# A change to a kernel

A Trainium2 kernel in raw Bass. Each change is traced through the code before it is run; then its result is given, and at the end why.

## The inputs

From the reference program:

~~~python
kernel_name = 'mk_decoder_preln_d4_seqx_r4_a9b01e'
~~~

The reference program's inputs, by name, type and shape:

~~~text
x: float32 [16, 112, 256]
ctx_768: float32 [16, 375, 192]
mask_BxS2_bf1: bool [16, 375]
L0_attn_mu_x: float32 [256]
L0_attn_W_x1: float32 [160, 256]
L0_attn_W_x2: float32 [256, 160]
L0_attn_x_bias: float32 [5, 256]
L0_attn_W_r: float32 [128, 256]
L0_attn_W_k: float32 [128, 256]
L0_attn_W_v: float32 [256, 256]
L0_attn_W_g: float32 [256, 256]
L0_attn_A_w: float32 [64, 256]
L0_attn_B_w: float32 [128, 64]
L0_attn_b_w: float32 [128]
L0_attn_bonus: float32 [4, 32]
L0_attn_gn_weight: float32 [256]
L0_attn_gn_bias: float32 [256]
L0_attn_W_o: float32 [256, 256]
L0_xattn_Wq: float32 [256, 256]
L0_xattn_bq: float32 [256]
L0_xattn_Wk: float32 [192, 256]
L0_xattn_bk: float32 [256]
L0_xattn_Wv: float32 [192, 256]
L0_xattn_bv: float32 [256]
L0_xattn_Wo: float32 [256, 256]
L0_xattn_bo: float32 [256]
L0_ffn_router_w: float32 [256, 8]
L0_ffn_w1: float32 [256, 1024]
L0_ffn_b1: float32 [1024]
L0_ffn_w2: float32 [1024, 256]
L0_ffn_b2: float32 [256]
L1_attn_pre_norm_w: float32 [256]
L1_attn_in_proj_w: float32 [768, 256]
L1_attn_short_w: float32 [768, 1, 3]
L1_attn_short_b: float32 [768]
L1_attn_log_poles: float32 [256, 16, 1]
L1_attn_residues: float32 [256, 16]
L1_attn_D_skip: float32 [256]
L1_attn_out_proj_w: float32 [256, 256]
L1_attn_post_norm_w: float32 [256]
L1_attn_l1_w: float32 [672, 256]
L1_attn_l2_w: float32 [672, 256]
L1_attn_l3_w: float32 [256, 672]
L1_xattn_Wq: float32 [256, 512]
L1_xattn_Wk: float32 [192, 512]
L1_xattn_Wv: float32 [192, 512]
L1_xattn_Wo: float32 [512, 256]
L1_xattn_bo: float32 [256]
L1_ffn_W1: float32 [8, 256, 1024]
L1_ffn_b1: float32 [8, 1024]
L1_ffn_W2: float32 [8, 512, 256]
L1_ffn_b2: float32 [8, 256]
L1_ffn_Wr: float32 [256, 8]
L1_ffn_br: float32 [8]
L2_attn_qkv_w: float32 [768, 256]
L2_attn_qkv_b: float32 [768]
L2_attn_kn_g: float32 [16]
L2_attn_kn_b: float32 [16]
L2_attn_vn_g: float32 [16]
L2_attn_vn_b: float32 [16]
L2_attn_temperature: float32 [16, 1, 1]
L2_attn_attn_bias: float32 [16, 16, 16]
L2_attn_p1_w: float32 [256, 256]
L2_attn_p1_b: float32 [256]
L2_attn_p2_w: float32 [256, 256]
L2_attn_p2_b: float32 [256]
L2_xattn_Wq: float32 [256, 256]
L2_xattn_Wk: float32 [192, 256]
L2_xattn_Wv: float32 [192, 256]
L2_xattn_Wo: float32 [256, 256]
L2_ffn_w_gate: float32 [8, 256]
L2_ffn_W1: float32 [8, 256, 1024]
L2_ffn_b1: float32 [8, 1024]
L2_ffn_W2: float32 [8, 1024, 256]
L2_ffn_b2: float32 [8, 256]
L3_attn_Wq: float32 [256, 256]
L3_attn_bq: float32 [256]
L3_attn_Wk: float32 [256, 256]
L3_attn_bk: float32 [256]
L3_attn_Wv: float32 [256, 256]
L3_attn_bv: float32 [256]
L3_attn_Wo: float32 [256, 256]
L3_attn_bo: float32 [256]
L3_attn_head_mask: float32 [16]
L3_xattn_Wq: float32 [256, 256]
L3_xattn_bq: float32 [256]
L3_xattn_Wk: float32 [256, 192]
L3_xattn_bk: float32 [256]
L3_xattn_Wv: float32 [256, 192]
L3_xattn_bv: float32 [256]
L3_ffn_w_gate: float32 [256, 16]
L3_ffn_w_noise: float32 [256, 16]
L3_ffn_W1: float32 [16, 256, 512]
L3_ffn_b1: float32 [16, 512]
L3_ffn_W2: float32 [16, 512, 256]
L3_ffn_b2: float32 [16, 256]
~~~

## The kernel

This version passes the check below. Parts that the changes do not touch are left out, as marked.

~~~python
from contextlib import ExitStack
import numpy as np
import concourse.bass as bass
from concourse import mybir
F32 = mybir.dt.float32
U8 = mybir.dt.uint8
ACT = mybir.ActivationFunctionType
ALU = mybir.AluOpType
AX = mybir.AxisListType
T, B, D = 112, 16, 256
N = T * B
S2, CD = 375, 192
# ... lines 13 to 23 left out
class Signal:
    def __init__(self, sem, base=HEAD):
        self.sem, self.base = sem, base
    def at(self, n):
        return self.sem, self.base + n
    def advance(self, n):
        self.base += n
class Chain:
    def __init__(self, eng, signal):
        self.eng, self.counter, self.n, self.start = eng, signal, 0, 0
    def link(self, ins):
        ins.then_inc(self.counter.sem, 1)
        self.n += 1
        self.eng.wait_ge(*self.counter.at(self.start + self.n))
# ... lines 38 to 41 left out
        self.per, self.done = per, self.start + self.n
# ... lines 43 to 47 left out
    def close(self):
        self.counter.advance(self.start + self.n)
class Core:
    def __init__(self, nc, ctx):
        self.nc, self.signals, self.tiles = nc, {}, 0
        self.X = ctx.enter_context(nc.sbuf_tensor("X", [T, B * D], F32))
        self.XT = ctx.enter_context(nc.sbuf_tensor("XT", [KP, 2, N], F32))
        self.ident = ctx.enter_context(nc.sbuf_tensor("ident", [KP, KP], F32))
        self.ps = ctx.enter_context(nc.psum_tensor("ps", [KP, 8, 512], F32))
        self.spark, self.sparks = ctx.enter_context(nc.sbuf_tensor("spark", [1, 64], F32)), 0
        for name in SIGNALS:
            self.signals[name] = Signal(ctx.enter_context(nc.semaphore(name)))
        for name in FROM_ZERO:
            self.signals[name] = Signal(ctx.enter_context(nc.semaphore(name)), 0)
    def tile(self, ctx, name, shape, dtype=F32):
        self.tiles += 1
        return ctx.enter_context(self.nc.sbuf_tensor(f"{name}_{self.tiles}", shape, dtype))
    def __getitem__(self, name):
        return self.signals[name]
    def advance(self, **events):
        for name, n in events.items():
            self.signals[name].advance(n)
# ... lines 70 to 72 left out
    def x(self, b):
        return self.X[:, bass.ds(b * D, D)]
SIGNALS = ["vec_step", "act_step", "pool_step",
           "pack_in", "const_in", "ctx_in0", "ctx_in1", "exp_in0", "exp_in1", "toep_in0", "toep_in1",
           "x_in", "x_out", "stats_done", "rstd_done", "norm_done", "norm_tr", "norm_ev",
# ... lines 78 to 85 stand in the diff
           "pv_mm", "ot_ev", "wo_mm", "res_done", "mask_done", "job_mm", "job_out", "ri_done",
# ... lines 87 to 93 stand in the diff
    def view(field, parts=None):
        off, p, cols = layout[field]
        return tile[0:(parts or p), off:off + cols]
# ... lines 97 to 99 left out
def layer_norm(k, pack=None, keep=None, rms_w=None, source=None, plain=True, ahead=None,
               meanwhile=None):
    nc = k.nc
    src = source if source is not None else k.X
    with ExitStack() as ctx:
        sb = lambda n, s: k.tile(ctx, n, s, F32)
# ... lines 106 to 111 left out
        xn = sb("ln_xn", [T, 4, D])
# ... lines 113 to 117 left out
        with nc.Block(no_gpsimd_drain=True) as block:
            @block.sync
            def _(sp):
                if pack is not None:
                    tile, dram, total = pack
                    h = total // 2
                    sp.dma_start(tile[:, 0:h], dram[:, 0:h]).then_inc(k["pack_in"].sem, 16)
                    sp.dma_start(tile[:, h:total], dram[:, h:total]).then_inc(k["pack_in"].sem, 16)
                    if ahead is not None:
                        ahead(sp)
                    sp.wait_ge(*k["pack_in"].at(32))
# ... lines 129 to 177 left out
            def _(g):
                for n in range(4 if two_pows else 2):
                    cols = slice(n % 2 * HB, (n % 2 + 1) * HB)
                    out = rstd if n < 2 else both
                    g.wait_ge(*stats.at(n + 1))
                    g.tensor_tensor(out[:, cols], tmp[:, cols], half[:, cols], ALU.pow).then_inc(rdone.sem, 1)
                if meanwhile is not None:
                    meanwhile(g)
            @block.tensor
            def _(pe):
                with pe.Fori(0, B // 4) as i:
                    for u in range(4):
                        pe.wait_ge(*ndone.at(4 * i + u + 1))
                        pe.wait_ge(*nev.at(4 * i + u - 3))
                        for c in range(2):
                            last = pe.transpose(k.ps[0:KP, u, c * T:(c + 1) * T], xn[:, u, c * KP:(c + 1) * KP],
                                                k.ident[0:T, 0:T])
                        last.then_inc(ntr.sem, 1)
# ... lines 196 to 212 left out
        k.advance(pack_in=32 if pack is not None else 0, stats_done=4 if two_pows else 2,
                  rstd_done=4 if two_pows else 2, norm_done=B, norm_tr=B, norm_ev=B)
def feed_forward(k, name, dram, layout, experts, rows, hidden, gated, act_fn, gates=None, src=None):
    nc = k.nc
    src = k.XT if src is None else src
    ring = min(hidden, 4)
# ... lines 219 to 221 left out
    pairs = max(experts // 2, 1)
# ... lines 223 to 326 left out
        k.advance(up_mm=n * hidden, up_act=n * hidden, up_used=n * hidden if gated else 0, down_mm=n,
                  down_added=n * GB, exp_in0=16 * ((experts + 1) // 2), exp_in1=16 * (experts // 2))
def router(k, E, w, bias, gates, mode):
    nc = k.nc
    with ExitStack() as ctx:
        sb = lambda n, s: k.tile(ctx, n, s, F32)
# ... lines 333 to 341 left out
        n_g = 1 if mode == "topk_sum" else E
        g3 = gates[:, :].rearrange("p (e b) -> p b e", b=B)
        with nc.Block(no_gpsimd_drain=True) as block:
# ... lines 345 to 375 left out
            def _(v):
# ... lines 377 to 404 left out
                else:
# ... lines 406 to 411 left out
                    else:
                        ch.link(v.tensor_tensor(ex[:, :, :], ex[:, :, :],
                                                inv[:, :].unsqueeze(2).broadcast_to([T, B, E]), ALU.mult))
# ... lines 415 to 457 stand in the diff
    gates = k.tile(ctx, name + "_gates", [T, spec["experts"] * B], F32)
    layer_norm(k, pack=(tile, dram, lay["_total"]))
    if spec["mode"] == "fixed":
        fixed_gates(k, gates, p("b2"))
    else:
        E = lay["router"][2] // 2
# ... lines 464 to 466 left out
    elay, edram = packs[name + "_experts"]
    feed_forward(k, name, edram, elay, spec["experts"], KP, spec["hidden"], spec["gated"], spec["act"], gates)
def fixed_gates(k, gates, b2):
    nc = k.nc
    logits = [0.0, 100.0, 0.0, 0.0]
    E = len(logits)
    with ExitStack() as ctx:
        sb = lambda n, s: k.tile(ctx, n, s, F32)
        ex = sb("fg_ex", [T, E])
        sm = sb("fg_sum", [T, 1])
        gT = sb("fg_gT", [E, T])
        br = sb("fg_b", [T, D])
        with nc.Block(no_gpsimd_drain=True) as block:
# ... lines 480 to 499 left out
            def _(act):
                act.wait_ge(*k["gate_v"].at(1))
                act.activation(ex[:, :], ex[:, :], ACT.Exp).then_inc(k["gate_a"].sem, 1)
                act.wait_ge(*k["gt_tr"].at(1))
                act.activation(gT[:, :], k.ps[0:E, 4, 0:T], ACT.Copy).then_inc(k["gt_ev"].sem, 1)
            @block.tensor
            def _(pe):
                pe.wait_ge(*k["gate_v"].at(2))
                pe.transpose(k.ps[0:E, 4, 0:T], ex[:, :], k.ident[0:T, 0:T]).then_inc(k["gt_tr"].sem, 1)
                pe.wait_ge(*k["gt_ev"].at(1))
                pe.matmul(k.ps[0:T, 6, 0:D], gT[:, :], b2, start=True, stop=True).then_inc(k["gb_mm"].sem, 1)
        k.advance(gate_v=2, gate_a=1, gt_tr=1, gt_ev=1, gb_mm=1)
# ... lines 512 to 517 left out
KT = 128
PICKS = 2
def token_tiles(E):
    return (PICKS * N + E * (KT - 1)) // KT
# ... lines 522 to 531 stand in the diff
    with ExitStack() as ctx:
        sb = lambda n, sh: k.tile(ctx, n, sh, F32)
        earlier, ones = sb("earlier", [T, T]), sb("ones", [T, T])
        chosen, slot, hit = sb("chosen", [T, E, B]), sb("slot_f", [T, E, B]), sb("hit", [T, E, B])
        total, sums = sb("total", [T, E, B]), sb("sums", [T, 2, E, B])
# ... lines 537 to 548 stand in the diff
                g.wait_ge(*s["rg_const"].at(1))
                g.affine_select(out=earlier[:, :], in_=ones[:, :], compare_op=ALU.is_gt, fill=0.0, base=0,
                                pattern=[[1, T]], channel_multiplier=-1).then_inc(s["rg_const"].sem, 1)
            @block.tensor
            def _(pe):
                pe.wait_ge(*s["rg_const"].at(2))
                pe.wait_ge(*s["rg_chosen"].at(1))
                pe.matmul(k.ps[0:T, 0, 0:E * B], earlier[:, :], flat(chosen), start=True, stop=True)
                pe.matmul(k.ps[0:T, 1, 0:E * B], ones[:, :], flat(chosen), start=True, stop=True).then_inc(
                    s["rg_counted"].sem, 1)
            @block.vector
            def _(v):
                ch = Chain(v, s["vec_step"])
                v.tensor_scalar(flat(chosen), gates[:, :], 0.0, None, ALU.is_gt).then_inc(s["rg_chosen"].sem, 1)
                v.wait_ge(*s["rg_chosen"].at(1))
# ... lines 564 to 593 left out
                ch.link(v.tensor_scalar(pick[:, 0, :], pick[:, 0, :], none, None, ALU.add))
                ch.link(v.scalar_tensor_tensor(hit[:, :, :], slot[:, :, :], 1.0, chosen[:, :, :], ALU.add,
                                               ALU.mult))
# ... lines 597 to 603 stand in the diff
                    ch.link(v.tensor_tensor(hit[:, :, :], hit[:, :, :], g3, ALU.mult))
# ... lines 605 to 629 stand in the diff
    first_cols = 2 * wide
    assert layout["w1"] == (0, KP, first_cols) and wide == 1024 and NT % 2 == 1
    rest = total - first_cols
    o2, ob = (layout[f][0] - first_cols for f in ("w2", "b1"))
    with ExitStack() as ctx:
        sb = lambda n, sh: k.tile(ctx, name + "_" + n, sh, F32)
        xs, xT = sb("xs", [KT, 2, D]), sb("xsT", [KP, 2, 2, KT])
# ... lines 637 to 642 left out
        x_in, y_out = [s["rg_in0"], s["rg_in1"]], [s["rg_out0"], s["rg_out1"]]
        def expert(eng, t):
            return nc.values_load(route.expert[0:1, bass.ds(t, 1)], engines=[eng], min_val=0,
# ... lines 646 to 689 stand in the diff
                    pe.wait_ge(*x_in[u].at(8 * (t - u) + 16))
                    pe.wait_ge(*s["rg_xT"].at(t - 1))
                    for c in range(2):
                        last = pe.transpose(k.ps[:, 4 + u, c * KT:(c + 1) * KT], xs[:, u, c * KP:(c + 1) * KP],
                                            k.ident[:, :])
                    last.then_inc(s["rg_turned"].sem, 1)
                def first_product(t, u):
                    pe.wait_ge(*s["rg_xT"].at(t + 1))
                    pe.wait_ge(*w_in[u].at(8 * (t - u) + 16))
                    pe.wait_ge(*s["rg_hT"].at(t - 1))
# ... lines 700 to 705 left out
                        last.then_inc(s["rg_up"].sem, 1)
# ... lines 707 to 714 left out
                    last.then_inc(s["rg_down"].sem, 1)
# ... lines 716 to 726 left out
            def _(act):
# ... lines 728 to 731 left out
                        s["rg_xT"].sem, 1)
                def step(t, u):
# ... lines 734 to 736 left out
                    if gated:
                        act.wait_ge(*s["rg_hT"].at(t))
                    else:
                        act.wait_ge(*s["rg_down"].at(t - 1))
                    for m in range(hidden):
                        if m == 4:
                            act.wait_ge(*s["rg_up"].at(2 * t + 2))
# ... lines 744 to 746 left out
                    last.then_inc(s["rg_first" if gated else "rg_hT"].sem, 1)
                copy_tokens(0, 0)
                in_turn(act, step)
            @block.vector
# ... lines 751 to 757 stand in the diff
                        copy_y(t - 1, 1 - u)
                    if gated:
                        e = expert(mybir.EngineType.DVE, t)
                        v.wait_ge(*s["rg_first"].at(t + 1))
                        v.wait_ge(*s["rg_up"].at(2 * t + 2))
                        v.wait_ge(*s["rg_down"].at(t - 1))
                        for m in range(hidden):
                            last = v.scalar_tensor_tensor(hT[:, u, m, :], k.ps[:, 2 * u + 1, m * KT:(m + 1) * KT],
                                                          weights[:, bass.ds(e * rest + (ob + 4 + m), 1)],
                                                          first[:, m, :], ALU.add, ALU.mult)
# ... lines 768 to 803 stand in the diff
    tile, p = pack_tile(k, ctx, name + "_pack", lay)
    elay, edram = packs[name + "_experts"]
    elay = dict(elay, _experts=E)
    first_cols, total = elay["w1"][2], elay["_total"]
    rest = total - first_cols
    weights = k.tile(ctx, name + "_weights", [KP, E * rest])
    gates = k.tile(ctx, name + "_gates", [T, E * B])
    xn = k.tile(ctx, name + "_xn", [T, B * D])
    route = Routing(k, ctx, E)
    def load_experts(sp):
        for e in range(E):
# ... lines 815 to 831 stand in the diff
    tile, p = pack_tile(k, ctx, name + "_pack", lay)
    pack = {f: p(f) for f in lay if f != "_total"}
    C = H * dh // KP
# ... lines 835 to 837 left out
    R = max(dh, 32)
    E = R // dh
# ... lines 840 to 842 left out
    TURNS = B // 2
# ... lines 844 to 847 left out
    sb = lambda n, sh, d=F32: k.tile(ctx, name + "_" + n, sh, d)
    src = sb("src", [KP, 2, 2, S2])
    KT = sb("kT", [KP, 2, C, S2])
# ... lines 851 to 871 left out
                         .broadcast_to([T, B * S2])).then_inc(s["x_in"].sem, 16)
    def constants(g):
        ch = Chain(g, s["pool_step"])
# ... lines 875 to 885 left out
    k.advance(pool_step=constants.links)
    if W == 4:
        places = {(0, "a"): ("K", 0), (0, "b"): ("K", 1), (1, "a"): ("O", 0), (1, "b"): ("Q", 0),
                  (2, "b"): ("V", 0), (3, "a"): ("V", 1), (3, "b"): ("V", 2)}
    else:
        places = {(0, "a"): ("K", 0), (0, "b"): ("K", 1), (1, "a"): ("K", 2), (1, "b"): ("K", 3),
                  (2, "a"): ("O", 0), (2, "b"): ("Q", 0), (3, "a"): ("V", 0), (3, "b"): ("V", 1),
                  (3, "c"): ("V", 2)}
    by_vector = ("K", "Q", "V", "O")
    TURN, OUT = 2, 3
    order = list(places.values())
# ... lines 897 to 910 left out
        if (p, at) not in places:
# ... lines 912 to 938 left out
        def _(sp):
            for b in (2, 3):
                sp.wait_ge(*job_mm.at(prepared(b - 2, J_V)))
                load_context(sp, b, b % 2)
            with sp.Fori(2, TURNS) as i:
                for u in range(2):
                    sp.wait_ge(*job_mm.at(prepared(i * 2 + u - 2, J_V)))
                    load_context(sp, i * 2 + u, u)
# ... lines 947 to 1190 left out
    k.advance(sc_mm=units, sc_read=units if clamp else 0, max_done=units * HALVES, exp_done=units, ri_done=units,
              prob_done=units, pt_mm=units * KN, pt_ev_a=units * KN, pv_mm=units // E, ot_ev=B, job_mm=B * JN, job_out=B * JN,
              x_in=16 if mask else 0, mask_done=B if mask else 0, ctx_in0=TURNS * 16, ctx_in1=TURNS * 16,
              pool_step=1 if "bo" in pack else 0)
def self_attention(k, ctx, name, packs):
    nc, s = k.nc, k.signals
    lay, dram = packs[name]
    tile, p = pack_tile(k, ctx, name + "_pack", lay)
    wq, wk, wv, wo = (chunks(p(n), 2) for n in ("wq", "wk", "wv", "wo"))
    sb = lambda n, sh: k.tile(ctx, name + "_" + n, sh, F32)
    UH, U, TURNS = 8, 4, B // 2
    TURN, OUT = 2, 3
    xs = sb("xs", [KP, 2, 2, T])
    KT = sb("kT", [KP, 2, 2, T])
# ... lines 1205 to 1213 left out
        ch = Chain(g, s["pool_step"])
# ... lines 1215 to 1221 left out
    k.advance(pool_step=3)
# ... lines 1223 to 1394 left out
    k.advance(sc_mm=units, max_done=units, exp_done=units, ri_done=units, prob_done=units, pt_mm=2 * units,
              pt_ev_a=2 * units, pv_mm=B, ot_ev=B, job_mm=3 * B, job_out=3 * B, xs_copied=B, pool_step=1)
# ... lines 1397 to 1416 left out
        f.update(qs=parity_scale(dh))
# ... lines 1418 to 1426 left out
    f.update(bq=columns(w["bq"]), bk=columns(w["bk"]), bv=on_rows(w["bv"]), bo=on_rows(w["bo"]),
             hm=columns(np.repeat(w["head_mask"], 16)), qs=parity_scale(16))
    return {name: packed(f)}
def sub_l3_xattn(k, ctx, name, packs):
    nc = k.nc
    lay, dram = packs[name]
# ... lines 1433 to 1436 left out
    sb = lambda n, sh: k.tile(ctx, name + "_" + n, sh, F32)
# ... lines 1438 to 1443 left out
    k.advance(pool_step=1)
    qT = sb("qT", [KP, 2, 2, T])
    KT = sb("kT", [KP, 2, 2, S2])
# ... lines 1447 to 1451 left out
    TURNS = B // 2
    with nc.Block(no_gpsimd_drain=True) as block:
        @block.sync
        def _(sp):
            with sp.Fori(0, TURNS) as i:
                for u in range(2):
                    sp.wait_ge(*s["v_mm"].at((i * 2 + u - 1) * KN))
                    sp.dma_start(src[0:CR, u, :, :], k.aps["in_ctx"][bass.ds(i * 2 + u, 1), :, :, :]
                                 .rearrange("b p c n -> (b p) c n")).then_inc(ctx_in[u].sem, 16)
# ... lines 1461 to 1565 left out
    k.advance(lin_mm=B, qm_done=B, kt_mm=2 * B, kt_ev=2 * B, v_mm=B * KN, v_ev=B * KN, sc_mm=B, max_done=B,
              exp_done=B, pt_mm=B, pt_ev_a=B, pv_mm=B, res_done=B, ctx_in0=TURNS * 16, ctx_in1=TURNS * 16)
# ... lines 1568 to 1581 left out
        sb = lambda n, sh: k.tile(ctx, "po_" + n, sh, F32)
# ... lines 1583 to 1640 left out
        k.advance(norm_done=B, norm_tr=B, norm_ev=B, wo_mm=B, res_done=B)
def sub_l0_attn(k, ctx, name, packs):
    nc = k.nc
    lay, dram = packs[name]
# ... lines 1645 to 1647 left out
    outer = lambda n, sh: k.tile(ctx, name + "_" + n, sh, F32)
    V = outer("V", [T, B * D])
    GV = outer("G", [T, B * D])
    R, K, E = (outer(n, [KP, N]) for n in ("R", "K", "E"))
    with ExitStack() as mid:
        sb = lambda n, sh: k.tile(mid, name + "_" + n, sh, F32)
# ... lines 1654 to 1815 left out
                def store(n, dst, rows, cols, fn, **kw):
                    act.wait_ge(*prod.at(n + 1))
                    act.activation(dst, k.ps[rows, bank(n), 0:cols], fn, **kw).then_inc(done.sem, 1)
# ... lines 1819 to 1838 left out
        k.advance(p_a=10 * G, p_b=10 * G, p_c=first_job(G), p_d=first_job(G), p_e=2, p_f=2, p_g=2 * G - 2)
    O = V
    rwkv_matrix(k, name, p, R, K, E, V, O)
    with ExitStack() as mid:
        sb = lambda n, sh: k.tile(mid, name + "_" + n, sh, F32)
# ... lines 1844 to 1869 left out
            def _(act):
                act.wait_ge(*s["p_a"].at(1))
                act.activation(sq[:, :], O[:, :], ACT.Square).then_inc(s["p_b"].sem, 1)
                act.activation(GV[:, :], GV[:, :], ACT.Silu).then_inc(s["p_b"].sem, 1)
            @block.gpsimd
            def _(g):
                g.wait_ge(*s["p_a"].at(2))
                g.tensor_tensor(rstd[:, :], var[:, :], half[:, :], ALU.pow).then_inc(s["p_c"].sem, 1)
        k.advance(p_a=2, p_b=2, p_c=1)
# ... lines 1879 to 1884 left out
        sb = lambda n, sh: k.tile(ctx, name + "_" + n, sh, F32)
# ... lines 1886 to 2084 left out
                def store(g, b):
                    n = g * GB + b
                    act.wait_ge(*outs.at(n + 1))
                    act.activation(O[:, n * D:(n + 1) * D], k.ps[0:T, 6 + b % 2, 0:D], ACT.Copy).then_inc(copied.sem, 1)
# ... lines 2089 to 2169 left out
        k.advance(rw_zero=3, rw_rb=1, **{"rw_" + n: G for n in ("sums", "exps", "q", "masked", "k", "kk", "p", "diag",
                                                                "diag_ev", "tr", "ad")},
                  **{"rw_" + n: B for n in ("tm", "lev", "taken", "whole", "out", "copied")})
# ... lines 2173 to 2178 left out
    for rows in (64, 96):
# ... lines 2180 to 2201 left out
        def _(pe):
            with pe.Fori(0, G) as g:
                for c in range(C):
                    pe.wait_ge(*s["lin_act"].at(g * C + c - C + 1))
                    for kc in range(2):
                        last = pe.matmul(k.ps[:, c, 0:GT], w[:, kc, c * KP:(c + 1) * KP],
                                         k.XT[:, kc, bass.ds(g * GT, GT)], start=(kc == 0), stop=(kc == 1))
                    last.then_inc(s["lin_mm"].sem, 1)
        if meanwhile is not None:
            @block.vector
            def _(v):
                meanwhile(v)
        @block.scalar
        def _(act):
            k.table(act, fn)
            with act.Fori(0, G) as g:
                for c in range(C):
                    act.wait_ge(*s["lin_mm"].at(g * C + c + 1))
                    act.activation(dst[:, c, bass.ds(g * GT, GT)], k.ps[:, c, 0:GT], fn,
                                   bias=bias[:, c:c + 1] if bias is not None else 0.0).then_inc(
                                       s["lin_act"].sem, 1)
    k.advance(lin_mm=G * C, lin_act=G * C)
def backwards(ap):
    step, n = ap.ap[-1]
    return bass.AP(tensor=ap.tensor, offset=ap.offset + (n - 1) * step, ap=[*ap.ap[:-1], [-step, n]])
TQ = 64
# ... lines 2228 to 2230 left out
    lay, dram = packs[name]
    tile, p = pack_tile(k, ctx, name + "_pack", lay)
    outer = lambda n, sh: k.tile(ctx, name + "_" + n, sh, F32)
# ... lines 2234 to 2238 left out
        sb = lambda n, sh: k.tile(mid, name + "_" + n, sh, F32)
# ... lines 2240 to 2248 left out
            ib = lambda n, sh: k.tile(inner, name + "_" + n, sh, F32)
# ... lines 2250 to 2260 left out
                def _(sp):
                    sp.wait_ge(*rows_ready.at(2))
                    sp.dma_start(rows_dram[T:2 * T - 1, :], zero[0:T - 1, :]).then_inc(rows_out.sem, 16)
                    sp.dma_start(rows_dram[0:T, :], hT[:, :]).then_inc(rows_out.sem, 16)
                    sp.wait_ge(*rows_out.at(32))
                    load_toeplitz(sp, 0)
                    load_toeplitz(sp, 1)
# ... lines 2268 to 2368 left out
            ib = lambda n, sh: k.tile(inner, name + "_" + n, sh, F32)
# ... lines 2370 to 2375 left out
                def _(sp):
                    for q in range(2, NQ):
                        sp.wait_ge(*prod.at((q - 1) * per))
                        load_toeplitz(sp, q)
# ... lines 2380 to 2418 left out
                    v.memset(xq[:, :, :, :], 0.0).then_inc(s["vec_step"].sem, 1)
# ... lines 2420 to 2441 left out
    k.advance(pool_step=1)
# ... lines 2443 to 2457 left out
    lay, dram = packs[name]
    tile, p = pack_tile(k, ctx, name + "_pack", lay)
    sb = lambda n, sh: k.tile(ctx, name + "_" + n, sh, F32)
# ... lines 2461 to 2465 left out
    xs = sb("xs", [KP, 2, 2, T])
# ... lines 2467 to 2476 left out
        ch = Chain(v, s["vec_step"])
# ... lines 2478 to 2598 left out
def build_program(nc, aps, layouts, layers):
    with ExitStack() as ctx:
# ... lines 2601 to 2603 left out
        with nc.Block(no_gpsimd_drain=True) as block:
            names = list(SIGNALS)
            @block.gpsimd
            def _(g):
                g.memset(k.spark[:, :], 0.0)
            def raise_all(eng, part):
                for name in names[part::4]:
                    eng.sem_inc(k[name].sem, HEAD)
            @block.vector
            def _(v):
                raise_all(v, 0)
            @block.scalar
            def _(act):
                raise_all(act, 1)
            @block.tensor
            def _(pe):
                raise_all(pe, 2)
# ... lines 2621 to 2629 stand in the diff
            def _(v):
                v.memset(routed_zeros[:, :], 0.0).then_inc(k["vec_step"].sem, 1)
                v.wait_ge(*k["vec_step"].at(1))
# ... lines 2633 to 2641 stand in the diff
                             aps["in_x"].rearrange("b t d -> t b d")).then_inc(k["x_in"].sem, 16)
                sp.wait_ge(*k["x_in"].at(16))
            @block.gpsimd
            def _(g):
                g.memset(k.ident[:, :], 0.0).then_inc(k["pool_step"].sem, 1)
                g.wait_ge(*k["pool_step"].at(1))
                g.affine_select(out=k.ident[:, :], in_=k.ident[:, :], compare_op=ALU.not_equal, fill=1.0, base=0,
                                pattern=[[-1, KP]], channel_multiplier=1).then_inc(k["pool_step"].sem, 1)
                g.wait_ge(*k["pool_step"].at(2))
# ... lines 2651 to 2661 left out
        with nc.Block(no_gpsimd_drain=True) as block:
            @block.sync
            def _(sp):
# ... lines 2665 to 2671 stand in the diff
    return v.reshape(-1, rows).T
def on_rows(v, parts=KP):
    return np.broadcast_to(v.reshape(1, -1), (parts, v.size))
# ... lines 2675 to 2683 left out
def host_ffn(name, a):
    w = {key[len(name) + 1:]: v for key, v in a.items() if key.startswith(name + "_")}
    if name == "L0_ffn":
        small = dict(router=by_rows(w["router_w"]), b2=w["b2"][None])
        experts = [dict(w1=by_rows(w["w1"]), w2=by_rows(w["w2"]), b1=columns(w["b1"]))]
    elif name == "L1_ffn":
        small = dict(router=by_rows(w["Wr"]), router_b=w["br"][:, None], b2=w["b2"])
        experts = [dict(w1=by_rows(w["W1"][e]), w2=by_rows(w["W2"][e]), b1=columns(w["b1"][e])) for e in range(8)]
    elif name == "L2_ffn":
        small = dict(router=by_rows(w["w_gate"].T), b2=w["b2"])
        experts = [dict(w1=by_rows(w["W1"][e]), w2=by_rows(w["W2"][e]), b1=columns(w["b1"][e])) for e in range(8)]
    else:
        small = dict(b2=w["b2"][:4])
# ... lines 2697 to 2702 stand in the diff
def lay_out(inputs, layers):
    a = {n: np.asarray(v) for n, v in inputs.items()}
# ... lines 2705 to 2732 left out
~~~

## The check

Each version is built for the chip and then run in the instruction-level simulator with its race detector on. The run must end, and the outputs must be finite and agree with the reference within bounds. A version can fail by a data race, a semaphore race, a deadlock, NaN or inf, wrong values, a read of memory that it has not written, or a refusal by the build. The simulator fills memory that was never written with NaN and refuses most reads of bytes that still belong to an earlier tile.

## Change 1, to the kernel above

~~~diff
--- before.py
+++ after.py
@@ -78,8 +78,8 @@
            "up_mm", "up_act", "up_used", "down_mm", "down_added",
            "lin_mm", "lin_act", "lin_vec",
            "rt_mm", "rt_ev", "rt_tr", "rt_lg", "gate_v", "gate_a", "gs_copied", "gt_tr", "gt_ev", "gb_mm", "gb_added",
-           "rows_zeroed", "rg_const", "rg_chosen", "rg_counted", "rg_placed", "rg_in0", "rg_in1", "rg_out0",
-           "rg_out1", "rg_turned", "rg_xT", "rg_up", "rg_w0", "rg_w1", "rg_first", "rg_hT", "rg_down", "rg_y",
+           "rows_zeroed", "rg_const", "rg_chosen", "rg_counted", "rg_hot", "rg_listed", "rg_put",
+           "rg_turned", "rg_xT", "rg_up", "rg_w0", "rg_w1", "rg_first", "rg_hT", "rg_down", "rg_y", "rg_got0", "rg_got1",
            "rg_added",
            "v_padded", "ones_row", "kt_mm", "kt_ev", "v_mm", "v_ev", "qm_done", "ctx_used", "xs_copied",
            "sc_mm", "sc_read", "max_done", "exp_done", "prob_done", "pt_mm", "pt_ev_a",
@@ -87,7 +87,7 @@
            "rw_sums", "rw_exps", "rw_q", "rw_masked", "rw_k", "rw_kk", "rw_p", "rw_diag", "rw_diag_ev", "rw_tr",
            "rw_ad", "rw_tm", "rw_lev", "rw_taken", "rw_whole", "rw_out", "rw_copied", "rw_zero", "rw_rb",
            "p_a", "p_b", "p_c", "p_d", "p_e", "p_f", "p_g", "p_h", "p_i", "p_j", "p_k", "p_l"]
-FROM_ZERO = ["rg_put", "rg_got0", "rg_got1", "rg_got2", "rg_got3"]
+FROM_ZERO = ["rg_in0", "rg_in1", "rg_out0", "rg_out1"]
 def pack_tile(k, ctx, name, layout):
     total = layout["_total"]
     tile = k.tile(ctx, name, [KP, total], F32)
@@ -415,43 +415,104 @@
                         ch.link(v.tensor_reduce(gates[:, :], ex[:, :, :], AX.X, ALU.add))
                 ch.close()
         k.advance(rt_mm=G, rt_ev=G, rt_tr=G, rt_lg=G, gate_v=1, gate_a=1)
-def add_second_biases(k, gates, n_g, b2, meanwhile=None):
+def add_second_biases(k, gates, n_g, b2, route=None, consts=None):
     g3 = gates[:, :].rearrange("p (e b) -> p b e", b=B)
+    s = k.signals
     with ExitStack() as ctx:
         gs = k.tile(ctx, "gates_in_order", [T, B, n_g], F32)
         gT = k.tile(ctx, "gates_turned", [n_g, B, T], F32)
+        if route is not None:
+            picks, part = PICKS * B, PICKS * B // 4
+            most = route.tiles + 2
+            sb = lambda n, sh: k.tile(ctx, n, sh, F32)
+            past, rest, place = sb("past", [T, picks, most]), sb("rest", [T, picks]), sb("place", [T, picks, KT])
+            owned = sb("owned", [T, picks, 2, most - 1])
+            chosen = route.pick[:, :, :].rearrange("p n b -> p (n b)")
+            marks, ranks, ids = consts
+            along = lambda ap, n: ap.unsqueeze(2).broadcast_to([T, ap.shape[1], n])
         with k.nc.Block(no_gpsimd_drain=True) as block:
-            if meanwhile is not None:
-                block.gpsimd(meanwhile)
             @block.tensor
             def _(pe):
-                pe.wait_ge(*k["gs_copied"].at(1))
+                def biases(i):
+                    b = 2 * i
+                    pe.wait_ge(*s["gt_ev"].at(b // 4 + 1))
+                    pe.wait_ge(*s["gb_added"].at(i - 1))
+                    for j in range(2):
+                        last = pe.matmul(k.ps[0:T, 4 + i % 2, j * D:(j + 1) * D], gT[:, b + j, :], b2, start=True,
+                                         stop=True)
+                    last.then_inc(s["gb_mm"].sem, 1)
+                def list_rows(c):
+                    pe.wait_ge(*s["rg_hot"].at(c + 1))
+                    for n in range(c * part, (c + 1) * part):
+                        last = pe.matmul(k.ps[0:KT, 6, 0:2 * (most - 1)], place[:, n, :],
+                                         owned[:, n, :, :].rearrange("p w q -> p (w q)"), start=(n == 0),
+                                         stop=(n == picks - 1))
+                    last.then_inc(s["rg_listed"].sem, 1)
+                pe.wait_ge(*s["gs_copied"].at(1))
                 for q in range(B // 4):
                     for j in range(4):
                         last = pe.transpose(k.ps[0:n_g, q, j * T:(j + 1) * T], gs[:, 4 * q + j, :],
                                             k.ident[0:T, 0:T])
-                    last.then_inc(k["gt_tr"].sem, 1)
-                for b in range(0, B, 2):
-                    pe.wait_ge(*k["gt_ev"].at(b // 4 + 1))
-                    pe.wait_ge(*k["gb_added"].at(b // 2 - 1))
-                    for j in range(2):
-                        last = pe.matmul(k.ps[0:T, 4 + b // 2 % 2, j * D:(j + 1) * D], gT[:, b + j, :], b2,
-                                         start=True, stop=True)
-                    last.then_inc(k["gb_mm"].sem, 1)
+                    last.then_inc(s["gt_tr"].sem, 1)
+                for i in range(4):
+                    biases(i)
+                for c in range(4):
+                    if route is not None:
+                        list_rows(c)
+                    if c < 2:
+                        biases(4 + 2 * c)
+                        biases(5 + 2 * c)
             @block.scalar
             def _(act):
                 for q in range(B // 4):
-                    act.wait_ge(*k["gt_tr"].at(q + 1))
+                    act.wait_ge(*s["gt_tr"].at(q + 1))
                     act.activation(gT[:, 4 * q:4 * q + 4, :], chunks(k.ps[0:n_g, q, 0:4 * T], 4),
-                                   ACT.Copy).then_inc(k["gt_ev"].sem, 1)
+                                   ACT.Copy).then_inc(s["gt_ev"].sem, 1)
             @block.vector
             def _(v):
-                v.tensor_copy(gs[:, :, :], g3).then_inc(k["gs_copied"].sem, 1)
-                for b in range(0, B, 2):
-                    v.wait_ge(*k["gb_mm"].at(b // 2 + 1))
-                    v.tensor_tensor(k.X[:, b * D:(b + 2) * D], k.ps[0:T, 4 + b // 2 % 2, 0:2 * D],
-                                    k.X[:, b * D:(b + 2) * D], ALU.add).then_inc(k["gb_added"].sem, 1)
-        k.advance(gs_copied=1, gt_tr=B // 4, gt_ev=B // 4, gb_mm=B // 2, gb_added=B // 2)
+                ch = Chain(v, s["vec_step"])
+                def add(i):
+                    b = 2 * i
+                    v.wait_ge(*s["gb_mm"].at(i + 1))
+                    v.tensor_tensor(k.X[:, b * D:(b + 2) * D], k.ps[0:T, 4 + i % 2, 0:2 * D],
+                                    k.X[:, b * D:(b + 2) * D], ALU.add).then_inc(s["gb_added"].sem, 1)
+                def own_tiles():
+                    ch.link(v.tensor_tensor(past[:, :, :], along(chosen, most),
+                                            marks.unsqueeze(1).broadcast_to([T, picks, most]), ALU.is_ge))
+                    ch.link(v.tensor_reduce(rest[:, :], past[:, :, :], AX.X, ALU.add))
+                    ch.link(v.tensor_scalar(rest[:, :], rest[:, :], -float(KT), float(KT), ALU.mult, ALU.add))
+                    ch.link(v.tensor_tensor(rest[:, :], rest[:, :], chosen, ALU.add))
+                    ch.link(v.tensor_tensor(past[:, :, 0:most - 1], past[:, :, 0:most - 1], past[:, :, 1:most],
+                                            ALU.subtract))
+                def own_rows():
+                    for w in range(2):
+                        last = v.tensor_tensor(owned[:, :, w, :], past[:, :, 0:most - 1],
+                                               along(ids[:, w * picks:(w + 1) * picks], most - 1), ALU.mult)
+                    ch.link(last)
+                def places(c):
+                    at = slice(c * part, (c + 1) * part)
+                    v.tensor_tensor(place[:, at, :], along(rest[:, at], KT),
+                                    ranks.unsqueeze(1).broadcast_to([T, part, KT]), ALU.is_equal).then_inc(
+                                        s["rg_hot"].sem, 1)
+                v.tensor_copy(gs[:, :, :], g3).then_inc(s["gs_copied"].sem, 1)
+                if route is None:
+                    for i in range(B // 2):
+                        add(i)
+                else:
+                    own_tiles()
+                    add(0)
+                    add(1)
+                    own_rows()
+                    for c in range(4):
+                        places(c)
+                        if c < 3:
+                            add(2 + 2 * c)
+                            add(3 + 2 * c)
+                    v.wait_ge(*s["rg_listed"].at(4))
+                    v.tensor_copy(route.rows[:, :, :].rearrange("p w q -> p (w q)"), k.ps[0:KT, 6, 0:2 * (most - 1)])
+                ch.close()
+        k.advance(gs_copied=1, gt_tr=B // 4, gt_ev=B // 4, gb_mm=B // 2, gb_added=B // 2,
+                  rg_hot=4 if route is not None else 0, rg_listed=4 if route is not None else 0)
 def sub_ffn(k, ctx, name, packs, spec):
     lay, dram = packs[name]
     tile, p = pack_tile(k, ctx, name + "_pack", lay)
@@ -522,10 +583,11 @@
 class Routing:
     def __init__(self, k, ctx, E):
         self.tiles = token_tiles(E)
-        self.slot = k.tile(ctx, "slot", [T, PICKS, B], mybir.dt.int32)
+        self.pick = k.tile(ctx, "pick", [T, PICKS, B], F32)
+        self.rows = k.tile(ctx, "rows", [KT, 2, self.tiles + 1], mybir.dt.int32)
         self.weight = k.tile(ctx, "weight", [T, PICKS, B], F32)
         self.expert = k.tile(ctx, "expert", [1, self.tiles + 2], mybir.dt.int32)
-def place_tokens(k, route, gates, E, steps, turns):
+def place_tokens(k, route, xn, gates, E, steps, turns):
     nc, s = k.nc, k.signals
     most = N // KT
     none = float((route.tiles + 1) * KT)
@@ -537,12 +599,17 @@
         over, used = sb("over", [T, E, most]), sb("used", [T, E])
         ends, start = sb("ends", [T, 2, E]), sb("start", [T, E])
         passed, owner = sb("passed", [1, route.tiles + 2, E]), sb("owner", [1, route.tiles + 2])
-        pick = sb("pick", [T, PICKS, B])
+        pick = route.pick
         two = sb("two", [T, B])
         flat = lambda ap: ap[:, :, :].rearrange("p e b -> p (e b)")
         by_token = lambda ap: ap[:, :, :].rearrange("p e b -> p b e")
         g3 = gates[:, :].rearrange("p (e b) -> p e b", e=E)
         with nc.Block(no_gpsimd_drain=True) as block:
+            @block.sync
+            def _(sp):
+                sp.wait_ge(*s["rows_zeroed"].at(32))
+                sp.dma_start(k.rows_x[1:1 + N, :].rearrange("(b t) d -> t b d", t=T),
+                             xn[:, :].rearrange("t (b d) -> t b d", b=B)).then_inc(s["rg_put"].sem, 16)
             @block.gpsimd
             def _(g):
                 g.memset(ones[:, :], 1.0).then_inc(s["rg_const"].sem, 1)
@@ -597,7 +664,6 @@
                 ch.link(v.tensor_reduce(pick[:, 1, :], by_token(hit), AX.X, ALU.max))
                 ch.link(v.tensor_scalar(pick[:, 1, :], pick[:, 1, :], 1.0, None, ALU.subtract))
                 ch.link(v.tensor_tensor(pick[:, 1, :], pick[:, 1, :], pick[:, 0, :], ALU.max))
-                v.tensor_copy(route.slot[:, :, :], pick[:, :, :]).then_inc(s["rg_placed"].sem, 1)
                 for n in range(PICKS):
                     ch.link(v.tensor_tensor(hit[:, :, :], slot[:, :, :],
                                             pick[:, n:n + 1, :].broadcast_to([T, E, B]), ALU.is_equal))
@@ -605,25 +671,16 @@
                     ch.link(v.tensor_reduce(route.weight[:, n, :], by_token(hit), AX.X, ALU.add))
                 ch.link(v.tensor_tensor(two[:, :], pick[:, 1, :], pick[:, 0, :], ALU.is_gt))
                 v.tensor_tensor(route.weight[:, 1, :], route.weight[:, 1, :], two[:, :], ALU.mult)
+                ch.link(v.tensor_scalar(two[:, :], two[:, :], -none, none, ALU.mult, ALU.add))
+                ch.link(v.tensor_tensor(pick[:, 1, :], pick[:, 1, :], two[:, :], ALU.add))
                 ch.link(v.tensor_tensor(passed[:, :, :], turns[:, :, :],
                                         ends[0:1, ea:ea + 1, :].broadcast_to([1, route.tiles + 2, E]), ALU.is_ge))
                 ch.link(v.tensor_reduce(owner[:, :], passed[:, :, :], AX.X, ALU.add))
                 ch.link(v.tensor_scalar(owner[:, :], owner[:, :], float(E - 1), None, ALU.min))
                 v.tensor_copy(route.expert[:, :], owner[:, :])
                 ch.close()
-        k.advance(rg_const=2, rg_chosen=1, rg_counted=1, rg_placed=1)
-def scatter_tokens(k, route, xn, rows):
-    s = k.signals
-    def scatter(g):
-        g.wait_ge(*s["rows_zeroed"].at(16))
-        for b in range(B):
-            for n in range(PICKS):
-                g.indirect_dma_start(rows[:, :],
-                                     bass.IndirectOffsetOnAxis(ap=route.slot[:, n, b:b + 1], axis=0),
-                                     xn[:, b * D:(b + 1) * D], None).then_inc(s["rg_put"].sem, 16)
-        g.wait_ge(*s["rg_put"].at(16 * PICKS * B))
-    return scatter
-def expert_tiles(k, route, name, weights, dram, layout, rows_in, rows_out, hidden, gated, act_fn):
+        k.advance(rg_const=2, rg_chosen=1, rg_counted=1)
+def expert_tiles(k, route, name, weights, dram, layout, hidden, gated, act_fn):
     nc, s = k.nc, k.signals
     NT, total = route.tiles, layout["_total"]
     wide = (2 if gated else 1) * hidden * KP
@@ -646,44 +703,53 @@
                                   max_val=layout["_experts"] - 1,
                                   skip_runtime_bounds_check_because="place_tokens clamps it to the experts")
         def in_turn(eng, step):
-            step(0, 0)
-            with eng.Fori(0, NT // 2) as i:
+            for t in range(3):
+                step(t, t % 2)
+            with eng.Fori(1, NT // 2) as i:
                 for u in range(2):
                     step(2 * i + u + 1, 1 - u)
         with nc.Block(no_gpsimd_drain=True) as block:
             @block.sync
             def _(sp):
-                def load(t, u):
-                    sp.dma_start(xs[:, u, :], rows_in[bass.ds(t * KT, KT), :]).then_inc(x_in[u].sem, 16)
                 def load_first(t, u):
                     e = expert(mybir.EngineType.SP, t)
                     sp.wait_ge(*s["rg_up"].at(2 * t - 2))
                     sp.dma_start(w1[:, u, :, :].rearrange("p c n -> p (c n)"),
                                  dram[bass.ds(e, 1), :, 0:first_cols].rearrange("e p n -> (e p) n")).then_inc(
                                      w_in[u].sem, 16)
-                def store(t, u):
-                    sp.wait_ge(*s["rg_y"].at(t + 1))
-                    sp.dma_start(rows_out[bass.ds(t * KT, KT), :], y[:, u, :]).then_inc(y_out[u].sem, 16)
                 for t in range(2):
-                    load(t, t)
                     load_first(t, t)
-                sp.wait_ge(*s["rg_turned"].at(1))
-                load(2, 0)
                 load_first(2, 0)
                 with sp.Fori(0, NT // 2) as i:
                     for u in range(2):
-                        t = 2 * i + u + 1
-                        sp.wait_ge(*s["rg_turned"].at(t + 1))
-                        load(t + 2, 1 - u)
-                        load_first(t + 2, 1 - u)
-                        store(t - 1, u)
-                store(NT - 1, 0)
-                sp.wait_ge(*x_in[0].at(16 * ((NT + 3) // 2)))
-                sp.wait_ge(*x_in[1].at(16 * ((NT + 2) // 2)))
+                        load_first(2 * i + u + 3, 1 - u)
                 sp.wait_ge(*w_in[0].at(16 * ((NT + 3) // 2)))
                 sp.wait_ge(*w_in[1].at(16 * ((NT + 2) // 2)))
-                sp.wait_ge(*y_out[0].at(16 * ((NT + 1) // 2)))
-                sp.wait_ge(*y_out[1].at(16 * (NT // 2)))
+            @block.gpsimd
+            def _(g):
+                def fetch(t):
+                    g.wait_ge(*s["rg_turned"].at(t - 1))
+                    g.indirect_dma_start(xs[:, t % 2, :], None, k.rows_x[:, :],
+                                         bass.IndirectOffsetOnAxis(ap=route.rows[:, 0, t:t + 1], axis=0)).then_inc(
+                                             x_in[t % 2].sem, 16)
+                def send(t):
+                    g.wait_ge(*s["rg_y"].at(t + 1))
+                    g.indirect_dma_start(k.rows_y[:, :],
+                                         bass.IndirectOffsetOnAxis(ap=route.rows[:, 1, t:t + 1], axis=0),
+                                         y[:, t % 2, :], None).then_inc(y_out[t % 2].sem, 16)
+                g.wait_ge(*s["rg_put"].at(16))
+                fetch(0)
+                fetch(1)
+                for t in range(NT):
+                    if t + 2 <= NT:
+                        fetch(t + 2)
+                    if t > 0:
+                        send(t - 1)
+                send(NT - 1)
+                g.wait_ge(*x_in[0].at(16 * ((NT + 2) // 2)))
+                g.wait_ge(*x_in[1].at(16 * ((NT + 1) // 2)))
+                g.wait_ge(*y_out[0].at(16 * ((NT + 1) // 2)))
+                g.wait_ge(*y_out[1].at(16 * (NT // 2)))
             @block.tensor
             def _(pe):
                 def turn_tokens(t, u):
@@ -751,7 +817,8 @@
             def _(v):
                 def copy_y(t, u):
                     v.wait_ge(*s["rg_down"].at(t + 1))
-                    v.wait_ge(*y_out[u].at(8 * (t - u)))
+                    if not (isinstance(t, int) and t < 2):
+                        v.wait_ge(*y_out[u].at(8 * (t - u)))
                     v.tensor_copy(y[:, u, :], k.ps[:, 6 + u, 0:D]).then_inc(s["rg_y"].sem, 1)
                 def step(t, u):
                     if not (isinstance(t, int) and t == 0):
@@ -768,36 +835,43 @@
                         last.then_inc(s["rg_hT"].sem, 1)
                 in_turn(v, step)
                 copy_y(NT - 1, 0)
-        k.advance(rg_in0=16 * ((NT + 3) // 2), rg_in1=16 * ((NT + 2) // 2), rg_out0=16 * ((NT + 1) // 2),
+        k.advance(rg_put=16, rg_in0=16 * ((NT + 2) // 2), rg_in1=16 * ((NT + 1) // 2), rg_out0=16 * ((NT + 1) // 2),
                   rg_out1=16 * (NT // 2), rg_turned=NT + 1, rg_xT=NT + 1, rg_up=2 * NT, rg_w0=16 * ((NT + 3) // 2),
                   rg_w1=16 * ((NT + 2) // 2), rg_hT=NT, rg_first=NT if gated else 0, rg_down=NT, rg_y=NT)
-def gather_results(k, route, name, rows):
+def gather_results(k, route, name):
     s = k.signals
-    ring = 4
+    parts = 8
+    per = B // parts
     with ExitStack() as ctx:
-        got = k.tile(ctx, name + "_got", [T, ring, PICKS * D], F32)
-        into = [s[f"rg_got{r}"] for r in range(ring)]
+        got = k.tile(ctx, name + "_got", [T, B, PICKS, D], F32)
+        into = [s[f"rg_got{r}"] for r in range(2)]
         with k.nc.Block(no_gpsimd_drain=True) as block:
-            @block.gpsimd
-            def _(g):
-                for b in range(B):
-                    if b >= ring:
-                        g.wait_ge(*s["rg_added"].at(b - ring + 1))
-                    for n in range(PICKS):
-                        g.indirect_dma_start(got[:, b % ring, n * D:(n + 1) * D], None, rows[:, :],
-                                             bass.IndirectOffsetOnAxis(ap=route.slot[:, n, b:b + 1], axis=0)
-                                             ).then_inc(into[b % ring].sem, 16)
+            def load(eng, r):
+                rows = k.rows_y[1:1 + PICKS * N, :].rearrange("(b n t) d -> t b n d", n=PICKS, t=T)
+                for q in range(r, parts, 2):
+                    if q >= 4:
+                        eng.wait_ge(*into[r].at(16 * (q // 2 - 1)))
+                    eng.dma_start(got[:, q * per:(q + 1) * per, :, :], rows[:, q * per:(q + 1) * per, :, :]).then_inc(
+                        into[r].sem, 16)
+                eng.wait_ge(*into[r].at(16 * (parts // 2)))
+            @block.sync
+            def _(sp):
+                load(sp, 0)
+            @block.scalar
+            def _(act):
+                load(act, 1)
             @block.vector
             def _(v):
                 ch = Chain(v, s["vec_step"])
                 for b in range(B):
-                    v.wait_ge(*into[b % ring].at(16 * PICKS * (b // ring + 1)))
-                    ch.link(v.scalar_tensor_tensor(k.x(b), got[:, b % ring, 0:D], route.weight[:, 0, b:b + 1],
-                                                   k.x(b), ALU.mult, ALU.add))
-                    v.scalar_tensor_tensor(k.x(b), got[:, b % ring, D:2 * D], route.weight[:, 1, b:b + 1],
-                                           k.x(b), ALU.mult, ALU.add).then_inc(s["rg_added"].sem, 1)
+                    q = b // per
+                    v.wait_ge(*into[q % 2].at(16 * (q // 2 + 1)))
+                    ch.link(v.scalar_tensor_tensor(k.x(b), got[:, b, 0, :], route.weight[:, 0, b:b + 1], k.x(b),
+                                                   ALU.mult, ALU.add))
+                    v.scalar_tensor_tensor(k.x(b), got[:, b, 1, :], route.weight[:, 1, b:b + 1], k.x(b), ALU.mult,
+                                           ALU.add).then_inc(s["rg_added"].sem, 1)
                 ch.close()
-        k.advance(rg_added=B, **{f"rg_got{r}": 16 * PICKS * (B // ring) for r in range(ring)})
+        k.advance(rg_added=B, **{f"rg_got{r}": 16 * (parts // 2) for r in range(2)})
 def sub_routed_ffn(k, ctx, name, packs, spec):
     E = spec["experts"]
     lay, dram = packs[name]
@@ -815,17 +889,16 @@
             sp.dma_start(weights[:, e * rest:(e + 1) * rest], edram[e, :, first_cols:total]).then_inc(k["exp_in0"].sem, 16)
     layer_norm(k, pack=(tile, dram, lay["_total"]), keep=xn, ahead=load_experts)
     router(k, E, chunks(p("router"), 2), p("router_b") if "router_b" in lay else None, gates, spec["mode"])
-    place_tokens(k, route, gates, E, p("steps").rearrange("p (e j) -> p e j", e=E),
+    place_tokens(k, route, xn, gates, E, p("steps").rearrange("p (e j) -> p e j", e=E),
                  p("turns").rearrange("p (t e) -> p t e", e=E))
-    add_second_biases(k, gates, E, p("b2"), meanwhile=scatter_tokens(k, route, xn, k.rows_in))
-    k.advance(rg_put=16 * PICKS * B)
+    add_second_biases(k, gates, E, p("b2"), route, (p("marks")[0:T, :], p("ranks")[0:T, :], p("ids")))
     with k.nc.Block(no_gpsimd_drain=True) as block:
         @block.tensor
         def _(pe):
             pe.wait_ge(*k["exp_in0"].at(16 * E))
     k.advance(exp_in0=16 * E)
-    expert_tiles(k, route, name, weights, edram, elay, k.rows_in, k.rows_out, spec["hidden"], spec["gated"], spec["act"])
-    gather_results(k, route, name, k.rows_out)
+    expert_tiles(k, route, name, weights, edram, elay, spec["hidden"], spec["gated"], spec["act"])
+    gather_results(k, route, name)
 def context_attention(k, ctx, name, packs, H, dh, mask=False, clamp=False):
     nc = k.nc
     lay, dram = packs[name]
@@ -2621,9 +2694,9 @@
             @block.sync
             def _(sp):
                 raise_all(sp, 3)
-        tiles = token_tiles(8) + 2
-        k.rows_in = nc.dram_tensor("rows_in", [tiles * KT, D], F32).ap()
-        k.rows_out = nc.dram_tensor("rows_out", [(tiles - 2) * KT, D], F32).ap()
+        blank = PICKS * N // KT + 1
+        k.rows_x = nc.dram_tensor("rows_x", [1 + N, D], F32).ap()
+        k.rows_y = nc.dram_tensor("rows_y", [blank * KT, D], F32).ap()
         routed_zeros = k.tile(ctx, "zeros", [KT, D])
         with nc.Block(no_gpsimd_drain=True) as block:
             @block.vector
@@ -2633,9 +2706,10 @@
             @block.scalar
             def _(act):
                 act.wait_ge(*k["vec_step"].at(1))
-                act.dma_start(k.rows_in.rearrange("(n p) d -> p n d", p=KT),
-                              routed_zeros[:, :].unsqueeze(1).broadcast_to([KT, tiles, D])).then_inc(
+                act.dma_start(k.rows_y.rearrange("(n p) d -> p n d", p=KT),
+                              routed_zeros[:, :].unsqueeze(1).broadcast_to([KT, blank, D])).then_inc(
                                   k["rows_zeroed"].sem, 16)
+                act.dma_start(k.rows_x[0:1, :], routed_zeros[0:1, :]).then_inc(k["rows_zeroed"].sem, 16)
             @block.sync
             def _(sp):
                 sp.dma_start(k.X[:, :].rearrange("t (b d) -> t b d", b=B),
@@ -2665,7 +2739,7 @@
                 sp.dma_start(aps["out"].rearrange("b t d -> t b d"),
                              k.X[:, :].rearrange("t (b d) -> t b d", b=B)).then_inc(k["x_out"].sem, 16)
                 sp.wait_ge(*k["x_out"].at(16))
-                sp.wait_ge(*k["rows_zeroed"].at(16))
+                sp.wait_ge(*k["rows_zeroed"].at(32))
 def by_rows(w, rows=KP):
     return w.reshape(-1, rows, w.shape[1]).transpose(1, 0, 2).reshape(rows, -1)
 def columns(v, rows=KP):
@@ -2697,6 +2771,12 @@
         experts = [dict(w1=by_rows(w["W1"][e]), w2=by_rows(w["W2"][e]), b1=columns(w["b1"][e])) for e in range(4)]
     if FFN[name]["experts"] == 8:
         small["steps"] = on_rows(np.tile(np.arange(N // KT, dtype=np.float32) * KT, 8))
+        at = np.arange(T, dtype=np.float32)[:, None]
+        pairs = np.arange(PICKS * B, dtype=np.float32)[None]
+        pick, batch = pairs // B, pairs % B
+        small["ids"] = np.concatenate([1 + batch * T + at, 1 + (batch * PICKS + pick) * T + at], axis=1)
+        small["marks"] = on_rows(np.arange(token_tiles(8) + 2, dtype=np.float32) * KT)
+        small["ranks"] = on_rows(np.arange(KT, dtype=np.float32))
         small["turns"] = on_rows(np.repeat(np.arange(token_tiles(8) + 2, dtype=np.float32), 8), 1)
     done = [packed(e) for e in experts]
     return {name: packed(small), name + "_experts": (np.stack([d[0] for d in done]), done[0][1])}
~~~

### Trace

1. The diff, hunk by hunk.
 - Names: `rg_placed` goes; `rg_hot`, `rg_listed` arrive; `rg_put`, `rg_got0/1` move to `SIGNALS`; `rg_in0/1`, `rg_out0/1` move to `FROM_ZERO`.
 - `add_second_biases`: adds tiles `past`, `rest`, `place`, `owned`; PSUM bank 6; 32 accumulating matmuls interleaved with the bias products in banks 4 and 5.
 - `Routing`: `pick` and `rows` (int32 [128, 2, 36]) replace `slot`.
 - `place_tokens`: SP stores `xn` to `rows_x`; a missing second pick is pushed up by `none`. `scatter_tokens` goes.
 - `expert_tiles`: gpsimd fetches and sends by index; SP only loads weights; three static steps.
 - `copy_y`: no `y_out` wait for t < 2.
 - `gather_results`: eight plain DMAs on SP and ACT, into `got` [T, 16, 2, 256], on `rg_got0/1`.
 - Setup: `rows_x` 1793 rows, `rows_y` 3712 rows, `rows_zeroed` to 32. Host: `ids`, `marks`, `ranks`.

2. Constants: `token_tiles(8)` = (3584 + 1016)//128 = 35, so `most` = 37, `picks` = 32, `part` = 8. `marks` has 37 columns, `ids` 64, `ranks` 128; their slices to T give [112, ...]. `rows` has 2*36 = 72 columns, equal to `2 * (most - 1)`. `rows_y` needs rows 1..3584 and has 3712. Shapes agree.

3. Does the listing arithmetic hold? For pick 300, `past` is 1 at marks 0, 128, 256: `rest` = 300 - 384 + 128 = 44, and the difference leaves a one at tile 2. A missing pick becomes pick0 + 4608, at least the last mark 36*128 = 4608, so all 37 marks pass and all 36 differences are zero. `ids` row 1 + b*112 + t matches `"(b t) d -> t b d"` behind `rows_x[1:1+N]`, and 1 + (2b + n)*112 + t matches `"(b n t) d -> t b n d"`. The in-place subtract reads one element ahead of what it writes with two tensor sources; the Trainium skill's vector page gives `tensor_tensor` no two-port mode, so the split-half overlap does not arise.

4. Can bank 6 be spoiled by the bias products between its matmuls? `start=(n == 0)` opens it once; biases write `4 + i % 2`, banks 4 and 5. The clear covers only the written bank. It closes.

5. Does PE lock with DVE there? PE: biases 0..3, list 0, biases 4, 5, list 1, biases 6, 7, lists 2, 3. DVE: add 0, 1, `own_rows`, places 0, add 2, 3, places 1, add 4, 5, places 2, add 6, 7, places 3. Biases 3 needs `gb_added` 2, met by add 1. List 0 needs `rg_hot` 1, before add 2. Biases 5 needs 4, met by add 3; biases 7 needs 6, met by add 5; list 2 needs the third `rg_hot`, which follows add 5. With `route` None all eight adds still match. No cycle. `owned` is ordered before `rg_hot` by the link on the second product.

6. Does the final copy read written bytes? `v.wait_ge(*s["rg_listed"].at(4))` covers all 32 matmuls, each writing 128 rows by 72 columns. The int32 conversion takes exact integers up to 3585.

7. In `place_tokens`, `route.weight[:, 1, :]` is multiplied by `two` unlinked, and the next instruction overwrites `two`. Is that unordered? It is a write after read on one engine. The skill calls VectorE strict FIFO and warns about reads after writes; it does not measure this direction. The same elements are read earlier in queue order. A small doubt remains.

8. Fetches: t = 0..35. `fetch(2)` waits `rg_turned` 1 (tile 0 turned, slot 0 free), `fetch(35)` waits 34 (tile 33 turned, slot 1). Each slot sees 18 fetches, 288; the final waits are 16*(37//2) = 288 and 16*(36//2) = 288. `rows` column 35 exists and is all zero. A later fetch on one semaphore is issued only after the earlier one was consumed by PE, so each count has one meaning.

9. Sends: slot 0 gets 18 (288), slot 1 gets 17 (272), equal to the final waits. `copy_y(2, 0)` waits `y_out[0]` at 16, `send(0)`. Steps run 0, 1, 2, then i = 1..16 gives t = 3..34. Static `copy_y` for t = 0, 1 skips a wait whose level would be zero. Send t-1 waits for `rg_y` at t while tiles through t+2 are already fetched; no lock shows on printed lines, though PE lines 708 to 726 are left out.

10. Weights: t = 0, 1, 2, then 3..36: 19 in slot 0 and 18 in slot 1, as the final waits say. `rg_up` at 2t-2 guards each slot and proves the previous load landed.

11. Blank slots all carry index 0, so sends of adjacent blank tiles both write row 0 of `rows_y`, and `y_out` orders only tiles two apart. Can this spoil a value? `rows_y[1:1 + PICKS * N, :]` never reads row 0, and `rows_x[0:1, :]` is zero, so the data is finite. Whether the detector resolves indexed rows is not shown; a possible DRAM overlap stays open.

12. Who writes `rows_x` before `fetch(0)`? SP waits `rows_zeroed` at 32, both zeroing DMAs, then stores, and gpsimd waits `rg_put` at 16, one DMA per layer, with `k.advance(rg_put=16)`. Closed.

13. `gather_results`, SP, r = 0: q = 0, 2, 4, 6. `if q >= 4:` leaves q = 0 and q = 2 issued back to back, both `.then_inc(into[r].sem, 16)` on `rg_got0`. VectorE waits `*into[q % 2].at(16 * (q // 2 + 1))`: for b = 0, level base + 16. Which increments can meet it? Each DMA adds up to 16 single steps from separate engines, for instance 8 from q = 0 and 8 from q = 2. The skill's DMA page states this exact case: with two DMAs in flight on one semaphore, a wait for the first can pass before it has fully landed, and completion is not FIFO per issuing engine.

14. Does anything order the two? There is no wait between q = 0 and q = 2. Before q = 4, SP's wait `16 * (q // 2 - 1)` = 16 is itself ambiguous, and q = 4 then joins q = 2 in flight. ACT does the same on `rg_got1` with q = 1, 3. The four-slot version had waited for 32, the full sum of both DMAs on a slot, and reused a slot only after `rg_added`; that protection is gone. Only the last wait, 64, is unambiguous.

15. Space: `got` grows from 8 to 32 KiB, and the listing tiles add about 30 KiB within their own scope, beside roughly 115 KiB of residents. Far from the limit.

16. Weighing: the routing arithmetic, indices and expert loop trace clean. The row-0 overlap and the write after read on `two` come earlier but are only possible. The shared `rg_got` semaphores are a fault on every schedule: the wait at 16 can be met by increments of two unordered DMAs. The forecast is a semaphore race in `gather_results`.

Verdict before the run: it fails with a semaphore race (chance of passing: 13 in 100).

### Result

The version failed with a data race.

~~~text
RaceCondition: Single-core race (core 0)
WRITE(rows_y) without proper synchronization with prior op WRITE(rows_y) that updates rg_out0 to 16, but this WRITE only waited on rg_out0 >= 0. Both are SDMA packets (numbered per (queue, engine) ring, over the whole run, in the order their producers registered them): prior is packets on SWDGE queue 0 (qPoolDynamic) engines 0,1,2,3,4,5,6,7,8,9,10,11,12,13,14,15 (#4 on engine 0); current is packets on SWDGE queue 0 (qPoolDynamic) engines 0,1,2,3,4,5,6,7,8,9,10,11,12,13,14,15 (#6 on engine 0): the two DMAs spray these bytes over their engines differently (or the simulator does not know which en [cut]
Prior Instruction I-10703 :  PL DMACopy out=[dt.float32@rows_y_set:[[256, 3712], [1, 256]]] in=[dt.float32@L1_ffn_y_185_set:[[512, 128], [1, 256]], dt.int32@rows_143_set+36:[[72, 128], [1, 1]], R[Pool_last_index_10701]] queue=qPoolDynamic mode=Copy oob_is_err=True cce_op=AluOpType.bypass single_packet=False ant_dge_precooked=False  update:S[rg_out0]+=16
Current Instruction I-10711 :  PL DMACopy out=[dt.float32@rows_y_set:[[256, 3712], [1, 256]]] in=[dt.float32@L1_ffn_y_185_set+256:[[512, 128], [1, 256]], dt.int32@rows_143_set+37:[[72, 128], [1, 1]], R[Pool_last_index_10709]] queue=qPoolDynamic mode=Copy oob_is_err=True cce_op=AluOpType.bypass single_packet=False ant_dge_precooked=False  update:S[rg_out1]+=16
~~~

## Trying a fix

Step 11 named this overlap on `rows_y`. Prior I-10703 is `send(0)`, raising `rg_out0` to 16; current I-10711 is `send(1)`, updating `rg_out1`; the engine text is cut. Each send needs its predecessor's full count. Steps 13 and 14's `rg_got` pairs need one too.

~~~diff
--- before.py
+++ after.py
@@ -735,4 +735,6 @@
                 def send(t):
                     g.wait_ge(*s["rg_y"].at(t + 1))
+                    if t > 0:
+                        g.wait_ge(*y_out[(t - 1) % 2].at(16 * ((t - 1) // 2 + 1)))
                     g.indirect_dma_start(k.rows_y[:, :],
                                          bass.IndirectOffsetOnAxis(ap=route.rows[:, 1, t:t + 1], axis=0),
@@ -850,6 +852,6 @@
                 rows = k.rows_y[1:1 + PICKS * N, :].rearrange("(b n t) d -> t b n d", n=PICKS, t=T)
                 for q in range(r, parts, 2):
-                    if q >= 4:
-                        eng.wait_ge(*into[r].at(16 * (q // 2 - 1)))
+                    if q >= 2:
+                        eng.wait_ge(*into[r].at(16 * (q // 2)))
                     eng.dma_start(got[:, q * per:(q + 1) * per, :, :], rows[:, q * per:(q + 1) * per, :, :]).then_inc(
                         into[r].sem, 16)
~~~

`send(1)` now waits for `rg_out0` at 16, `send(2)` for `rg_out1` at 16, up to `send(34)` at 272, so no two scatters overlap. Counts stay 288 and 272, and each wait needs only an issued send, so no lock appears. In `gather_results` each load follows the previous full count, so VectorE's waits have one meaning. Repeated index 0 inside one scatter remains, in a row never read; a hidden fault in code not yet reached is the main risk. Chance of passing: 83 in 100.

The patched version passed the check.

The pass confirms that ordering the sends closes the fault. It cannot say whether the checker resolves rows, since the patch orders every pair. "Each send needs its predecessor's full count" is too strong for a chip: there, sends that share no row need no wait, so the overlap of neighbouring sends is given up. The `gather_results` hunk, reasonable by the DMA page, was never tested alone. The patched version was not run on a chip.

## Why change 1 failed

The Trainium skill's DMA page decides it: a queue orders no two DMAs' writes; a completion semaphore does. Before the change, SP stored to `rows_out[bass.ds(t * KT, KT), :]`, separate rows for each tile. Now 35*128 = 4480 slots hold at most 3584 picks, leaving at least 896 blanks on row 0; the count places none in particular tiles. Only the checker objects to this pair: `rows_y[1:1 + PICKS * N, :]` never reads row 0.

The trace in hindsight. Step 11 reached the cause, then left it open because the detector's handling of indexed rows was unknown. That question decided only whether the failure was certain. A checker blind to indices sees every send cover `rows_y`; one that resolves them sees row 0 shared wherever two unordered sends have blanks. The step tested whether values could spoil, whereas the check also fails on an unordered overlap. It also spoke of blank tiles, when one blank slot in each of two unordered tiles suffices, and it never counted the blanks.

Step 16 then put steps 13 and 14 first, though every send of a layer precedes that layer's `gather_results`. Its statement that the expert loop traces clean is false, since the sends that the check refused stand in that loop. The fault those steps describe is supported by the DMA page but was not run, since the run stopped earlier. The patched version does not have it: each engine waits for `16 * (q // 2)` before its next load, so one load is in flight per semaphore.

The write after read on `two` in step 7 stays in the patched version, and no run objected. Step 6's 3585 is one too high: the largest listed row is 3584, which changes nothing.

To carry over. When two DMA stores can write the same bytes, such as a dummy row for padding slots, look for what orders them, such as a completion wait; this check asks for an order even if the row is never read. Rank this by when it is met against later faults.
